# A change to a kernel

A Trainium2 kernel in raw Bass. Each change is traced through the code before it is run; then its result is given, and at the end why.

## The inputs

From the reference program:

~~~python
kernel_name = 'mk_prb_d1_jaxref_r4_10bb3b'
~~~

The reference program's inputs, by name, type and shape:

~~~text
L0_attn_x: float32 [1, 4096, 256]
L0_attn_W_in: float32 [256, 768]
L0_attn_b_in: float32 [768]
L0_attn_k0: float32 [1, 256, 128]
L0_attn_k1: float32 [1, 256, 128]
L0_attn_gamma: float32 [256]
L0_attn_beta: float32 [256]
L0_attn_W_out: float32 [256, 256]
L0_attn_b_out: float32 [256]
L0_ffn_w_gate: int32 [768, 256]
L0_ffn_w_up: int32 [768, 256]
L0_ffn_w_down: int32 [256, 768]
~~~

## The kernel

This version passes the check below. Parts that the changes do not touch are left out, as marked.

~~~python
from contextlib import ExitStack
import concourse.bass as bass
from concourse import mybir
P = 128
ALU = mybir.AluOpType
ACT = mybir.ActivationFunctionType
F32 = mybir.dt.float32
F16 = mybir.dt.float16
BF16 = mybir.dt.bfloat16
I32 = mybir.dt.int32
U32 = mybir.dt.uint32
AX = mybir.AxisListType
def hyena_ffn_kernel(nc, x, W_in, b_in, k0, k1, gamma, beta, W_out, b_out, w_gate, w_up, w_down, out):
    T, D = x.shape[1], x.shape[2]
    K = k0.shape[2]
    H = w_gate.shape[0]
    NB = T // P
    KD = D // P
    HB = H // P
    CG = 16
    CH = CG // 2
    NG = D // CG
    CR = 32
    NR = D // CR
    CUTS = (0, 4, 12, 20, 28, NB)
    NBATCH = len(CUTS) - 1
    PB = 8
    NPB = NB // PB
    CHUNK = 512
    TPC = CHUNK // P
    NCHUNK = T // CHUNK
    STEPS = NCHUNK * HB
    SG = STEPS // NG
    PAIRS = 3 * HB // 2
    W = 2 * K
    PER_V = D * 2 * W
    EPS = 1e-5
    TINY = 1e-30
    EXPONENT = 0x7F800000
    XN_MAX = 16.0
    TOP = 2.0 ** 15
    KTOP = 2.0 ** 8
    EXACT = 2048.0
# ... lines 44 to 47 left out
    taps_seq = nc.dram_tensor("taps_seq", [2 * PER_V + K], F16, kind="Internal").ap()
    with ExitStack() as ctx:
        def sb(name, shape, dt=F32):
            return ctx.enter_context(nc.sbuf_tensor(name, shape, dt))
        def sem(name):
            return ctx.enter_context(nc.semaphore(name))
        def bank(name):
            return ctx.enter_context(nc.psum_tensor(name, [P, 512], F32))
        res = sb("res", [P, NB, D])
        xT = sb("xT", [P, 4, T], F16)
# ... lines 58 to 62 left out
        wgu = sb("wgu", [P, 2, KD, 2 * H], F16)
        wd = sb("wd", [P, 2, HB, D], F16)
# ... lines 65 to 67 left out
        hhl = sb("hhl", [P, 3, 2, CHUNK], F16)
# ... lines 69 to 93 left out
        def borrow(name, flat, n):
            at[name] = at.get(name, 0) + n
            assert at[name] <= flat.shape[1]
            return flat[:, at[name] - n:at[name]]
# ... lines 98 to 118 left out
        bank_g, bank_u = bank("bank_g"), bank("bank_u")
        bank_d = [bank(f"bank_d{i}") for i in range(2)]
# ... lines 121 to 144 left out
        unit_ready, unit_tp, unit_h, unit_l = sem("unit_ready"), sem("unit_tp"), sem("unit_h"), sem("unit_l")
        proj_mm, proj_ev, vx_ready, vh_ready, vl_ready = (
            sem("proj_mm"), sem("proj_ev"), sem("vx_ready"), sem("vh_ready"), sem("vl_ready"))
        res_ready, bout_added = sem("res_ready"), sem("bout_added")
        band_loaded = [[sem(f"band_loaded{v}{h}") for h in range(2)] for v in range(2)]
        conv_mm = [sem(f"conv_mm{i}") for i in range(2)]
        y1_ready, y1h_ready, y1l_ready, y2_ready, ymax_ready = (
            sem("y1_ready"), sem("y1h_ready"), sem("y1l_ready"), sem("y2_ready"), sem("ymax_ready"))
        gate_mm, up_mm, sg_ready, h_ready, hh_ready, hl_ready, down_mm, folded = (
            sem("gate_mm"), sem("up_mm"), sem("sg_ready"), sem("h_ready"), sem("hh_ready"), sem("hl_ready"),
            sem("down_mm"), sem("folded"))
        wo_max, wo_tp, wo_rm, wo_all, wo_ready = sem("wo_max"), sem("wo_tp"), sem("wo_rm"), sem("wo_all"), sem("wo_ready")
        st_ready, ysc_ready, y_tp, yh_ready, yl_ready, out_mm, out_ready = (
            sem("st_ready"), sem("ysc_ready"), sem("y_tp"), sem("yh_ready"), sem("yl_ready"), sem("out_mm"), sem("out_ready"))
        out_stored = sem("out_stored")
        def c(i, n=1):
            return cst[:, i:i + n]
        C_MAX, C_REC, C_POW, C_SC = 0, 3, 6, 9
        C_GS, C_HS, C_FS, C_T = 12, 13, 14, 15
        C_OP, C_OM, C_OS = 16, 17, 18
        def col(ap, i):
            return ap[:, i:i + 1]
        def pair_src(q):
            if q < HB:
                return gu_int[:, 2 * q:2 * q + 2, :], c(C_SC + q // (HB // 2))
            j = q - HB
            return wd_int[:, :, j * D:(j + 1) * D], c(C_SC + 2)
        def pair_dst(q, e):
            if q < HB:
                return wgu[:, e, :, 2 * q * P:2 * (q + 1) * P]
            j = q - HB
            return wd[:, e, 2 * j:2 * j + 2, :]
        def batch_of(b):
            return max(m for m in range(NBATCH) if CUTS[m] <= b)
        def bank_after(G, j):
            if G >= NG - 2:
                return None
            where = {(0, 1): 0, (0, 2): 1, (1, 0): 2, (1, 1): 3}.get((G % 2, j))
            return None if where is None else NPB * (G // 2 + 1) + where
        block = ctx.enter_context(nc.Block())
        @block.sync
        def _(sp):
            for m in range(NBATCH):
                s = slice(CUTS[m], CUTS[m + 1])
                sp.dma_start(res[:, s, :], x_v[:, s, :]).then_inc(x_loaded[m], 16)
                if m == 1:
                    for h in range(KD):
                        sp.dma_start(kin[:, h, 0, :], k0[0, h * P:(h + 1) * P, :]).then_inc(k_loaded, 16)
                        sp.dma_start(kin[:, h, 1, :], k1[0, h * P:(h + 1) * P, :]).then_inc(k_loaded, 16)
            sp.dma_start(gu_int[:, 0:HB, :], w_gate.rearrange("(u p) d -> p u d", p=P)).then_inc(int_loaded, 16)
            sp.dma_start(gu_int[:, HB:2 * HB, :], w_up.rearrange("(u p) d -> p u d", p=P)).then_inc(int_loaded, 16)
            sp.dma_start(wd_int[:, :, :], w_down.rearrange("(a p) h -> p a h", p=P)).then_inc(int_loaded, 16)
            sp.dma_start(bout[:, :], bass.AP(b_out.tensor, b_out.offset, [[0, P], [1, D]])).then_inc(bout_loaded, 16)
            sp.dma_start(wout[:, :, :], W_out.rearrange("(k p) n -> p k n", p=P)).then_inc(wout_loaded, 16)
            sp.wait_ge(kpad_ready, 2)
            for h in range(KD):
                for v in range(2):
                    dst = bass.AP(taps_seq.tensor, taps_seq.offset + v * PER_V + h * P * 2 * W, [[2 * W, P], [1, 2 * W]])
                    sp.dma_start(dst, kpd[:, h, v, :, :].rearrange("p e w -> p (e w)")).then_inc(kpad_stored, 16)
            tail = bass.AP(taps_seq.tensor, taps_seq.offset + 2 * PER_V, [[K, 1], [1, K]])
            sp.dma_start(tail, kpd[0:1, 0, 0, 0, 0:K]).then_inc(kpad_stored, 16)
            sp.wait_ge(kpad_stored, 16 * 5)
            for G in range(NG):
                for v in range(2):
                    for h in range(2):
                        if G == 0 and v == 0:
                            sp.wait_ge(wql_ready, 2)
                        elif G == 0:
                            sp.wait_ge(unit_ready, HB)
                        else:
                            sp.wait_ge(conv_mm[v], 2 * (G - 1) + h + 1)
                        src = bass.AP(taps_seq.tensor, taps_seq.offset + v * PER_V + (G * CG + h * CH) * 2 * W, [[1, P], [1, CH * 2 * W]])
                        sp.dma_start(bands[:, v, h * CH:(h + 1) * CH, :, :].rearrange("p c e w -> p (c e w)"), src).then_inc(band_loaded[v][h], 16)
            SB = 4
            for i in range(NB // SB):
                sp.wait_ge(out_ready, SB * i + SB)
                sp.dma_start(out_v[:, SB * i:SB * (i + 1), :], res[:, SB * i:SB * (i + 1), :]).then_inc(out_stored, 16)
            sp.wait_ge(out_stored, 16 * (NB // SB))
        @block.tensor
        def _(pe):
            def mm(o, w, m, start, stop):
                return nc.tensor.matmul(o, w, m, start=start, stop=stop, skip_group_check=True)
            pe.wait_ge(consts_ready, 1)
# ... lines 228 to 232 left out
            def transpose_x(b):
                pe.wait_ge(xn_ready, b + 1)
                if b >= 3:
                    pe.wait_ge(xl_ready, b - 2)
                if b in CUTS:
                    s = slice(b, CUTS[batch_of(b) + 1])
                    pe.wait_ge(r2_ready, batch_of(b) + 1)
                    mm(x_bank[b % 3][:, D:D + s.stop - s.start], flip, r2[:, s], True, True)
                for k in range(KD):
                    last = nc.tensor.transpose(x_bank[b % 3][:, k * P:(k + 1) * P], xn[:, b % 4, k * P:(k + 1) * P], ident32[:, :])
                last.then_inc(x_tp, 1)
            def project_x1(b):
                pe.wait_ge(xr_ready, b + 1)
                if b >= 4 and b % 2 == 0:
                    pe.wait_ge(x1_ready, b - 2)
                o = bank_c[(b // 2) % 2][:, (b % 2) * D:(b % 2 + 1) * D]
                n = 0
                for e, f in ((0, 0), (1, 0), (0, 1)):
                    for k in range(KD):
                        last = mm(o, xr[:, b % 4, 2 * e + k, :], wq[:, f, k, D:2 * D], n == 0, n == 5)
                        n += 1
                last.then_inc(x1_mm, 1)
            def project(n, b):
                r = n // NPB
                o = bank_p[n % 2][:, (b % PB) * 2 * CR:(b % PB + 1) * 2 * CR].rearrange("p (i c) -> p i c", i=2)
                i = 0
                for e, f in ((0, 0), (1, 0), (0, 1)):
                    for k in range(KD):
                        w = wq[:, f, k, :].rearrange("p (i c) -> p i c", i=3)[:, 0:3:2, r * CR:(r + 1) * CR]
                        last = mm(o, xT[:, 2 * e + k, b * P:(b + 1) * P], w, i == 0, i == 5)
                        i += 1
                return last
            def project_bank(n):
                pe.wait_ge(proj_ev, n - 1)
                for b in range(PB * (n % NPB), PB * (n % NPB + 1)):
                    last = project(n, b)
                last.then_inc(proj_mm, 1)
            def transpose_pair(q):
                pe.wait_ge(unit_ready, q + 1)
                if q > 0:
                    pe.wait_ge(unit_l, q)
                for k in range(2):
                    for r in range(2):
                        last = nc.tensor.transpose(w_bank[:, (2 * k + r) * P:(2 * k + r + 1) * P], unit_f[:, r, k * P:(k + 1) * P], ident32[:, :])
                last.then_inc(unit_tp, 1)
            def beta_weights():
                pe.wait_ge(bbc_ready, 1)
                for i in range(2):
                    for k in range(KD):
                        last = mm(bank_p[i][:, 0:half], bbc[:, k, :], win[:, k, i * half:(i + 1) * half], k == 0, k == KD - 1)
                last.then_inc(beta_mm, 1)
            def scale_columns():
                pe.wait_ge(scl_ready, 1)
                for i in range(6):
                    last = mm(w_bank[:, i:i + 1], scl[:, i * P:(i + 1) * P], ident32[:, 0:1], True, True)
                last.then_inc(sdg_mm, 1)
            def first_stage(b):
                if b < NB:
                    transpose_x(b)
                if b == 2:
                    beta_weights()
                if b == 3:
                    scale_columns()
                if b == 4:
                    pe.wait_ge(wqh_ready, 2)
                    pe.wait_ge(wql_ready, 2)
                if b == 11:
                    pe.wait_ge(pm_ready, 1)
                    nc.tensor.transpose(w_bank[:, 0:P], pmw[:, :], ident32[:, :]).then_inc(pm_tp, 1)
                if b == 13:
                    pe.wait_ge(rm_ready, 1)
                    mm(w_bank[:, 0:4], ones[:, :], dgm[:, 0:4], True, True).then_inc(max_mm, 1)
                p = b - 4
                if p >= 0:
                    project_x1(p)
                    if p == 0:
                        pe.wait_ge(bin_ready, 1)
                    if p % PB == 0 and p // PB >= 2:
                        pe.wait_ge(proj_ev, p // PB - 1)
                    last = project(p // PB, p)
                    if p % PB == PB - 1:
                        last.then_inc(proj_mm, 1)
                if b >= 16 and b % 2 == 0 and (b - 16) // 2 < PAIRS:
                    transpose_pair((b - 16) // 2)
            def gate_up(n, general):
                h = n % HB
                tok = slice(n // HB * CHUNK, (n // HB + 1) * CHUNK)
                terms = [(0, 0), (1, 0)] + ([(0, 1)] if general else [])
                for o, u, free, done in ((bank_g, h, sg_ready, gate_mm), (bank_u, HB + h, h_ready, up_mm)):
                    if n > 0:
                        pe.wait_ge(free, n)
                    i = 0
                    for e, f in terms:
                        for k in range(KD):
                            last = mm(o[:, :], wgu[:, f, k, u * P:(u + 1) * P], xT[:, 2 * e + k, tok], i == 0, i == KD * len(terms) - 1)
                            i += 1
                    last.then_inc(done, 1)
            def down(n, general):
                h = n % HB
                pe.wait_ge(hh_ready, n + 1)
                pe.wait_ge(hl_ready, n + 1)
                if h == 0 and n > 0:
                    pe.wait_ge(folded, 2 * (n // HB))
                terms = [(0, 0), (1, 0)] + ([(0, 1)] if general else [])
                for t in range(TPC):
                    o = bank_d[t // 2][:, (t % 2) * D:(t % 2 + 1) * D]
                    for i, (e, f) in enumerate(terms):
                        last = mm(o, hhl[:, n % 3, e, t * P:(t + 1) * P], wd[:, f, h, :], h == 0 and i == 0 and t % 2 == 0,
                                  h == HB - 1 and i == len(terms) - 1)
                last.then_inc(down_mm, 1)
            def conv_channel(G, v, i):
                r, g = divmod(G, 2)
                if i % CH == 0:
                    pe.wait_ge(band_loaded[v][i // CH], 16 * (G + 1))
                if v == 0 and i == 0:
                    if g == 0:
                        pe.wait_ge(vh_ready, NPB * (r + 1))
                        pe.wait_ge(vl_ready, NPB * (r + 1))
                    if G > 0:
                        pe.wait_ge(y1_ready, G)
                    else:
                        pe.wait_ge(x1_ready, NB)
                if v == 1 and i == 0:
                    pe.wait_ge(y1h_ready, G + 1)
                    pe.wait_ge(y1l_ready, G + 1)
                    if G > 0:
                        pe.wait_ge(y2_ready, G)
                if v == 0:
                    hi, lo = (vhl[:, r % 2, e, g * CG + i, :] for e in range(2))
                else:
                    hi, lo = (y1hl[:, e, i, :] for e in range(2))
                o = bank_c[v][:, i * NB:(i + 1) * NB]
                T0 = [bands[:, v, i, f, (1 - v) * P:(2 - v) * P] for f in range(2)]
                T1 = [bands[:, v, i, f, v * P:(v + 1) * P] for f in range(2)]
                mm(o, T0[0], hi, True, False)
                mm(o, T0[0], lo, False, False)
                mm(o[:, 1:NB], T1[0], hi[:, 0:NB - 1], False, False)
                mm(o[:, 1:NB], T1[0], lo[:, 0:NB - 1], False, False)
                mm(o[:, 1:NB], T1[1], hi[:, 0:NB - 1], False, False)
                last = mm(o, T0[1], hi, False, True)
                if i % CH == CH - 1:
                    last.then_inc(conv_mm[v], 1)
            def convolve(G, v):
                for i in range(CG):
                    conv_channel(G, v, i)
            def ffn_step(n, general):
                gate_up(n, general)
                if n >= 2:
                    down(n - 2, general)
            def find_wo_max():
                pe.wait_ge(wo_max, 1)
                nc.tensor.transpose(bank_p[0][:, 0:P], pmw[:, :], ident32[:, :]).then_inc(wo_tp, 1)
            def spread_wo_max():
                pe.wait_ge(wo_rm, 1)
                mm(bank_p[0][:, 0:4], ones[:, :], dgm[:, 0:4], True, True).then_inc(wo_all, 1)
            def body(general):
                for b in range(FORK, NB + 4):
                    first_stage(b)
                pe.wait_ge(unit_h, PAIRS)
                pe.wait_ge(unit_l, PAIRS)
                for G in range(NG):
                    if G == NG - 2:
                        find_wo_max()
                    ffn_step(SG * G, general)
                    if G == NG - 2:
                        spread_wo_max()
                    if bank_after(G, 0) is not None:
                        project_bank(bank_after(G, 0))
                    convolve(G, 0)
                    ffn_step(SG * G + 1, general)
                    if bank_after(G, 1) is not None:
                        project_bank(bank_after(G, 1))
                    convolve(G, 1)
                    ffn_step(SG * G + 2, general)
                    if bank_after(G, 2) is not None:
                        project_bank(bank_after(G, 2))
                for n in (STEPS - 2, STEPS - 1):
                    down(n, general)
            FORK = 17
            for b in range(FORK):
                first_stage(b)
            pe.wait_ge(ffn_consts, 1)
            general = pe.value_load(flag[0:1, 0:1], min_val=0, max_val=1)
            with pe.If(general > 0):
                body(True)
            with pe.Else():
                body(False)
            def transpose_y(b):
                pe.wait_ge(ysc_ready, b + 1)
                if b >= 4:
                    pe.wait_ge(yl_ready, b - 3)
                for k in range(KD):
                    last = nc.tensor.transpose(y_bank[b % 4][:, k * P:(k + 1) * P], ysc[:, b % 4, k * P:(k + 1) * P], ident32[:, :])
                last.then_inc(y_tp, 1)
            def project_out(b):
                pe.wait_ge(yh_ready, b + 1)
                pe.wait_ge(yl_ready, b + 1)
                if b >= 4:
                    pe.wait_ge(out_ready, b - 3)
                elif b == 2:
                    pe.wait_ge(folded, 2 * NCHUNK)
                o = o_bank[b % 4][:, 0:D]
                n = 0
                for e, f in ((0, 0), (1, 0), (0, 1)):
                    for k in range(KD):
                        last = mm(o, yT[:, b % 4, 2 * e + k, :], wo[:, f, k, :], n == 0, n == 5)
                        n += 1
                last.then_inc(out_mm, 1)
            pe.wait_ge(wo_ready, 1)
            pe.wait_ge(y2_ready, NG)
            for b in range(NB + 2):
                if b < NB:
# ... lines 445 to 448 left out
        def _(act):
# ... lines 450 to 462 left out
            def normalise(b):
                if b in CUTS:
                    act.wait_ge(r_ready, batch_of(b) + 1)
                if b >= 4:
                    act.wait_ge(x_tp, b - 3)
                nc.scalar.activation(xn[:, b % 4, :], res[:, b, :], ACT.Identity, bias=col(nmr, b), scale=col(r1, b)).then_inc(xn_ready, 1)
            def round_x(b):
                act.wait_ge(x_tp, b + 1)
                nc.scalar.copy(xT[:, 0:KD, b * P:(b + 1) * P],
                               x_bank[b % 3][:, 0:D].rearrange("p (k t) -> p k t", k=KD)).then_inc(xh_ready, 1)
            def reverse_x(b):
                act.wait_ge(xl_ready, b + 1)
                if b >= 4:
                    act.wait_ge(x1_mm, b - 3)
                nc.scalar.copy(xr[:, b % 4, :, ::-1], xT[:, :, b * P:(b + 1) * P]).then_inc(xr_ready, 1)
            def round_v(n):
                r, m = divmod(n, NPB)
                act.wait_ge(vx_ready, n + 1)
                nc.scalar.copy(vhl[:, r % 2, 0, :, PB * m:PB * (m + 1)], vx[:, r % 2, 0, :, PB * m:PB * (m + 1)]).then_inc(vh_ready, 1)
            def round_pair(q):
                act.wait_ge(unit_tp, q + 1)
                nc.scalar.copy(pair_dst(q, 0), w_bank[:, :].rearrange("p (k t) -> p k t", k=2)).then_inc(unit_h, 1)
            normalise(0)
            normalise(1)
            for b in range(NB + 6):
# ... lines 488 to 495 left out
                if 0 <= b - 2 < NB:
                    reverse_x(b - 2)
                if b >= 17 and b % 2 == 1 and (b - 17) // 2 < PAIRS:
                    round_pair((b - 17) // 2)
                if b >= 13 and (b - 13) % PB == 0:
                    round_v((b - 13) // PB)
            def silu(n):
                act.wait_ge(gate_mm, n + 1)
                if n >= 2:
                    act.wait_ge(hl_ready, n - 1)
                nc.scalar.activation(sgh[:, n % 2, :], bank_g[:, :], ACT.Silu, scale=c(C_GS)).then_inc(sg_ready, 1)
            def round_h(n):
                act.wait_ge(h_ready, n + 1)
                if n >= 3:
                    act.wait_ge(down_mm, n - 2)
                nc.scalar.copy(hhl[:, n % 3, 0, :], sgh[:, n % 2, :]).then_inc(hh_ready, 1)
            def round_y1(G):
                act.wait_ge(y1_ready, G + 1)
                if G > 0:
                    act.wait_ge(conv_mm[1], 2 * G)
                nc.scalar.copy(y1hl[:, 0, :, :], y1f[:, :, :]).then_inc(y1h_ready, 1)
            def round_bank_after(G, j):
                if G >= 0 and bank_after(G, j) is not None:
                    round_v(bank_after(G, j))
            act.wait_ge(ffn_consts, 1)
            act.wait_ge(kpad_stored, 16 * 5)
            for G in range(NG):
                silu(SG * G)
                round_h(SG * G)
                round_bank_after(G - 1, 2)
                round_y1(G)
                silu(SG * G + 1)
                round_bank_after(G, 0)
                round_h(SG * G + 1)
                silu(SG * G + 2)
                round_bank_after(G, 1)
                round_h(SG * G + 2)
            def scale_y(b):
                if b >= 4:
                    act.wait_ge(y_tp, b - 3)
                nc.scalar.activation(ysc[:, b % 4, :], x1y2[:, :, b:b + 1].rearrange("p c o -> p (c o)"), ACT.Copy,
                                     scale=col(st[:, 0, :], b)).then_inc(ysc_ready, 1)
            def round_y(b):
                act.wait_ge(y_tp, b + 1)
                if b >= 4:
                    act.wait_ge(out_mm, b - 3)
                o = y_bank[b % 4][:, 0:D]
                nc.scalar.copy(yT[:, b % 4, 0:KD, :], o.rearrange("p (k t) -> p k t", k=KD)).then_inc(yh_ready, 1)
            act.wait_ge(st_ready, 1)
            for b in range(NB + 2):
# ... lines 546 to 550 left out
        def _(dve):
            chain = [0]
            def link(ins):
                chain[0] += 1
                ins.then_inc(dve_chain, 1)
                dve.wait_ge(dve_chain, chain[0])
            def power_of_two(dst, src, scale):
                link(nc.vector.tensor_scalar(dst, src, TINY, None, ALU.max))
                link(nc.vector.reciprocal(dst, dst))
                link(nc.vector.tensor_scalar(dst.bitcast(U32), dst.bitcast(U32), EXPONENT, None, ALU.bitwise_and))
                return nc.vector.tensor_scalar(dst, dst, scale, None, ALU.mult)
            def layernorm_stats(m):
                dve.wait_ge(x_loaded[m], 16)
                for b in range(CUTS[m], CUTS[m + 1]):
                    last = nc.vector.bn_stats(stats[:, b - CUTS[m], :], res[:, b, :])
                link(last)
                for b in range(CUTS[m], CUTS[m + 1]):
                    last = nc.vector.bn_aggr(mv[:, b, :], stats[:, b - CUTS[m], :])
                last.then_inc(stats_ready, 1)
            def split_x(b):
                dve.wait_ge(xh_ready, b + 1)
                if b in CUTS:
                    s = slice(b, CUTS[batch_of(b) + 1])
                    nc.vector.tensor_copy(r2r[:, s], x_bank[b % 3][:, D:D + s.stop - s.start]).then_inc(r2r_ready, 1)
                nc.vector.tensor_tensor(xT[:, KD:2 * KD, b * P:(b + 1) * P], x_bank[b % 3][:, 0:D].rearrange("p (k t) -> p k t", k=KD),
                                        xT[:, 0:KD, b * P:(b + 1) * P], ALU.subtract).then_inc(xl_ready, 1)
            def evict_x1(b):
                dve.wait_ge(x1_mm, b + 1 if b % 2 else b + 2)
                if b == 0:
                    dve.wait_ge(bias_ready, 1)
                if b in CUTS:
                    dve.wait_ge(r2r_ready, batch_of(b) + 1)
                o = bank_c[(b // 2) % 2][:, (b % 2) * D:(b % 2 + 1) * D]
                nc.vector.scalar_tensor_tensor(out=x1y2[:, :, b:b + 1].rearrange("p c o -> p (c o)"), in0=o, scalar=col(r2r, b),
                                               in1=bias[:, D:2 * D], op0=ALU.mult, op1=ALU.add).then_inc(x1_ready, 1)
            def scale_bank(n):
                r, m = divmod(n, NPB)
                dve.wait_ge(proj_mm, n + 1)
                blocks = slice(PB * m, PB * (m + 1))
                r2b = bass.AP(r2.tensor, r2.offset + PB * m, [r2.ap[0], [0, 2 * CR], [1, PB]])
                nc.vector.tensor_tensor(vx[:, r % 2, :, :, blocks].rearrange("p i c b -> p (i c) b"),
                                        bank_p[n % 2][:, :].rearrange("p (b c) -> p c b", b=PB), r2b, ALU.mult).then_inc(proj_ev, 1)
            def split_pair(q):
                dve.wait_ge(unit_h, q + 1)
                nc.vector.tensor_tensor(pair_dst(q, 1), w_bank[:, :].rearrange("p (k t) -> p k t", k=2), pair_dst(q, 0),
                                        ALU.subtract).then_inc(unit_l, 1)
# ... lines 597 to 609 left out
            def split_input_weights():
                for k in range(KD):
                    dve.wait_ge(wqh_ready, k + 1)
                    nc.vector.tensor_tensor(wq[:, 1, k, :], wgm[:, k, :], wq[:, 0, k, :], ALU.subtract).then_inc(wql_ready, 1)
            def input_bias():
                dve.wait_ge(beta_mm, 1)
                for i in range(2):
                    cols = slice(i * half, (i + 1) * half)
                    last = nc.vector.tensor_tensor(bin_row[:, cols], bank_p[i][:, 0:half], bin_row[:, cols], ALU.add)
                last.then_inc(bin_ready, 1)
# ... lines 620 to 654 left out
            for b in range(1, NB + 7):
# ... lines 656 to 682 left out
                if b >= 18 and b % 2 == 0 and (b - 18) // 2 < PAIRS:
                    split_pair((b - 18) // 2)
            def hidden(n):
                dve.wait_ge(sg_ready, n + 1)
                dve.wait_ge(up_mm, n + 1)
                nc.vector.scalar_tensor_tensor(out=sgh[:, n % 2, :], in0=bank_u[:, :], scalar=c(C_HS), in1=sgh[:, n % 2, :],
                                               op0=ALU.mult, op1=ALU.mult).then_inc(h_ready, 1)
            def split_h(n):
                dve.wait_ge(hh_ready, n + 1)
                nc.vector.tensor_tensor(hhl[:, n % 3, 1, :], sgh[:, n % 2, :], hhl[:, n % 3, 0, :], ALU.subtract).then_inc(hl_ready, 1)
            def fold(chunk):
                dve.wait_ge(down_mm, HB * (chunk + 1))
                dve.wait_ge(bout_added, TPC * (chunk + 1))
                for a in range(2):
                    tiles = res[:, TPC * chunk + 2 * a:TPC * chunk + 2 * a + 2, :].rearrange("p b d -> p (b d)")
                    nc.vector.scalar_tensor_tensor(out=tiles, in0=bank_d[a][:, :], scalar=c(C_FS), in1=tiles,
                                                   op0=ALU.mult, op1=ALU.add).then_inc(folded, 1)
            def gate_1(G):
                dve.wait_ge(conv_mm[0], 2 * (G + 1))
                nc.vector.scalar_tensor_tensor(out=y1f[:, :, :].rearrange("p c b -> p (c b)"), in0=bank_c[0][:, :], scalar=Y1_SCALE,
                                               in1=x1y2[:, G * CG:(G + 1) * CG, :].rearrange("p c b -> p (c b)"),
                                               op0=ALU.mult, op1=ALU.mult).then_inc(y1_ready, 1)
            def split_y1(G):
                dve.wait_ge(y1h_ready, G + 1)
                nc.vector.tensor_tensor(y1hl[:, 1, :, :], y1f[:, :, :], y1hl[:, 0, :, :], ALU.subtract).then_inc(y1l_ready, 1)
            def gate_2(G):
                r, g = divmod(G, 2)
                dve.wait_ge(conv_mm[1], 2 * (G + 1))
                nc.vector.tensor_tensor(x1y2[:, G * CG:(G + 1) * CG, :].rearrange("p c b -> p (c b)"), bank_c[1][:, :],
                                        vx[:, r % 2, 1, g * CG:(g + 1) * CG, :].rearrange("p c b -> p (c b)"), ALU.mult).then_inc(y2_ready, 1)
            def token_max(G):
                dve.wait_ge(y2_ready, G + 1)
                nc.vector.tensor_reduce(ymax[:, G, :], x1y2[:, G * CG:(G + 1) * CG, :].rearrange("p c b -> p b c"),
                                        AX.X, ALU.max, apply_absolute_value=True).then_inc(ymax_ready, 1)
            def scale_bank_after(G, j):
                if G >= 0 and bank_after(G, j) is not None:
                    scale_bank(bank_after(G, j))
            def output_weights():
                link(nc.vector.tensor_tensor(qch[:, :], sdg[:, 0:2], sdg[:, 2:4], ALU.mult))
                link(nc.vector.tensor_scalar(qch[:, :], qch[:, :], Y1_SCALE, None, ALU.mult))
                link(nc.vector.tensor_tensor(qch[:, :], qch[:, :], sdg[:, 4:6], ALU.mult))
                link(nc.vector.tensor_tensor(qch[:, :], qch[:, :], kmax[:, 1, :, 0], ALU.mult))
                link(nc.vector.tensor_tensor(qch[:, :], qch[:, :], kmax[:, 1, :, 1], ALU.mult))
                link(nc.vector.reciprocal(qch[:, :], qch[:, :]))
                dve.wait_ge(wout_loaded, 16)
                for k in range(KD):
                    last = nc.vector.tensor_scalar(wout[:, k, :], wout[:, k, :], col(qch, k), None, ALU.mult)
                link(last)
                nc.vector.tensor_reduce(pmw[:, 0:1], wout[:, :, :].rearrange("p k n -> p (k n)"), AX.X, ALU.max,
                                        apply_absolute_value=True).then_inc(wo_max, 1)
            def diagonal_of_maxima():
                dve.wait_ge(wo_tp, 1)
                link(nc.vector.tensor_reduce(c(C_T), bank_p[0][:, 0:P], AX.X, ALU.max))
                nc.vector.tensor_scalar(dgm[:, :], ident32[:, :], c(C_T), None, ALU.mult).then_inc(wo_rm, 1)
            def split_output_weights():
                dve.wait_ge(wo_all, 1)
                link(nc.vector.tensor_copy(c(C_OM), bank_p[0][:, 0:1]))
                link(power_of_two(c(C_OS), c(C_OM), TOP / 8))
                for k in range(KD):
                    last = nc.vector.tensor_scalar(wout[:, k, :], wout[:, k, :], c(C_OS), None, ALU.mult)
                link(last)
                link(nc.vector.tensor_copy(wo[:, 0, :, :], wout[:, :, :]))
                nc.vector.tensor_tensor(wo[:, 1, :, :], wout[:, :, :], wo[:, 0, :, :], ALU.subtract).then_inc(wo_ready, 1)
            for G in range(NG):
                scale_bank_after(G - 1, 2)
                if G == NG - 2:
                    diagonal_of_maxima()
                hidden(SG * G)
                scale_bank_after(G, 0)
                split_h(SG * G)
                gate_1(G)
                split_y1(G)
                hidden(SG * G + 1)
                split_h(SG * G + 1)
                if G >= 2 and G % 2 == 0:
                    fold(G // 2 - 1)
                scale_bank_after(G, 1)
                gate_2(G)
                token_max(G)
                hidden(SG * G + 2)
                if G == NG - 4:
                    output_weights()
                if G == NG - 2:
                    split_output_weights()
                split_h(SG * G + 2)
            dve.wait_ge(ymax_ready, NG)
            link(nc.vector.tensor_reduce(st[:, 2, :], ymax[:, :, :].rearrange("p g b -> p b g"), AX.X, ALU.max))
            link(power_of_two(st[:, 0, :], st[:, 2, :], TOP))
            nc.vector.tensor_scalar(st[:, 1, :], st[:, 0, :], c(C_OS), None, ALU.mult).then_inc(st_ready, 1)
            dve.wait_ge(st_ready, 1)
            link(nc.vector.reciprocal(st[:, 1, :], st[:, 1, :]))
            def split_y(b):
                dve.wait_ge(yh_ready, b + 1)
                o = y_bank[b % 4][:, 0:D]
                nc.vector.tensor_tensor(yT[:, b % 4, KD:2 * KD, :], o.rearrange("p (k t) -> p k t", k=KD), yT[:, b % 4, 0:KD, :],
                                        ALU.subtract).then_inc(yl_ready, 1)
            def finish(b):
                dve.wait_ge(out_mm, b + 1)
                o = o_bank[b % 4][:, 0:D]
                nc.vector.scalar_tensor_tensor(out=res[:, b, :], in0=o, scalar=col(st[:, 1, :], b), in1=res[:, b, :],
                                               op0=ALU.mult, op1=ALU.add).then_inc(out_ready, 1)
            for b in range(NB + 3):
                if b < NB:
                    split_y(b)
                if b == 1:
                    fold(NCHUNK - 1)
                    dve.wait_ge(folded, 2 * NCHUNK)
                if b >= 3:
                    finish(b - 3)
        @block.gpsimd
        def _(pool):
            chain = [0]
            def link(ins):
                chain[0] += 1
                ins.then_inc(pool_chain, 1)
                pool.wait_ge(pool_chain, chain[0])
# ... lines 799 to 809 left out
            def layernorm_scales(m):
# ... lines 811 to 821 left out
                nc.gpsimd.tensor_tensor(r2[:, s], ls0[:, s], half_power, ALU.pow).then_inc(r2_ready, 1)
            def add_bias(n):
                r, m = divmod(n, NPB)
                pool.wait_ge(proj_ev, n + 1)
                tile = vx[:, r % 2, :, :, PB * m:PB * (m + 1)]
                row = bias[:, :]
                off = bass.AP(row.tensor, row.offset + r * CR, [row.ap[0], [2 * D, 2], [1, CR], [0, PB]])
                nc.gpsimd.tensor_tensor(tile, tile, off, ALU.add).then_inc(vx_ready, 1)
            def split_v(n):
                r, m = divmod(n, NPB)
                blocks = slice(PB * m, PB * (m + 1))
                pool.wait_ge(vh_ready, n + 1)
                nc.gpsimd.tensor_tensor(vhl[:, r % 2, 1, :, blocks], vx[:, r % 2, 0, :, blocks], vhl[:, r % 2, 0, :, blocks],
                                        ALU.subtract).then_inc(vl_ready, 1)
            def pair(q):
                src, s = pair_src(q)
                if q > 0:
                    pool.wait_ge(unit_tp, q)
                nc.gpsimd.tensor_scalar(unit_f[:, :, :], src, s, None, ALU.mult).then_inc(unit_ready, 1)
            def taps():
                pool.wait_ge(kscale_ready, 1)
                for h in range(KD):
                    for v in range(2):
                        last = nc.gpsimd.tensor_scalar(kin[:, h, v, :], kin[:, h, v, :], kmax[:, 1, h, v:v + 1], None, ALU.mult)
                link(last)
                spans = ((kin[:, :, 0, ::-1], slice(P, 2 * P)), (kin[:, :, 1, :], slice(P - 1, 2 * P - 1)))
                for v, (taps, where) in enumerate(spans):
                    last = nc.gpsimd.tensor_copy(kpd[:, :, v, 0, where], taps)
                link(last)
                for v, (taps, where) in enumerate(spans):
                    nc.gpsimd.tensor_tensor(kpd[:, :, v, 1, where], taps, kpd[:, :, v, 0, where], ALU.subtract).then_inc(kpad_ready, 1)
            def residual(b):
                pool.wait_ge(xn_ready, b + 1)
                link(nc.gpsimd.tensor_scalar(res[:, b, :], res[:, b, :], col(r1p, b), col(nmr, b), ALU.mult, ALU.add))
                nc.gpsimd.tensor_tensor(res[:, b, :], res[:, b, :], bout[:, :], ALU.add).then_inc(bout_added, 1)
# ... lines 857 to 862 left out
            layernorm_scales(3)
            add_bias(0)
            layernorm_scales(4)
            pool.wait_ge(ffn_consts, 1)
            for q in range(PAIRS):
                if q == 3 or q == 7:
                    add_bias((q + 1) // 4)
                pair(q)
                if q in (1, 5):
                    split_v(q // 4)
            split_v(2)
            pool.wait_ge(bout_loaded, 16)
            residual(0)
            residual(1)
            add_bias(3)
            residual(2)
            residual(3)
            split_v(3)
            def bank_of(G, j):
                return bank_after(G, j) if G >= 0 else None
            for G in range(NG):
                late = bank_of(G - 1, 2)
                if late is not None:
                    add_bias(late)
                first = bank_of(G, 0)
                if first is not None:
                    add_bias(first)
                for n in (late, first):
                    if n is not None:
                        split_v(n)
                if G < NG - 2:
                    for i in range(2):
                        residual(TPC * (G // 2 + 1) + 2 * (G % 2) + i)
                second = bank_of(G, 1)
                if second is not None:
                    add_bias(second)
                    split_v(second)
_INS = ["L0_attn_x", "L0_attn_W_in", "L0_attn_b_in", "L0_attn_k0", "L0_attn_k1", "L0_attn_gamma", "L0_attn_beta",
        "L0_attn_W_out", "L0_attn_b_out", "L0_ffn_w_gate", "L0_ffn_w_up", "L0_ffn_w_down"]
def kernel(**inputs):
    import numpy as np
    import concourse.bacc as bacc
    from concourse.bass_utils import run_bass_kernel_spmd
    nc = bacc.Bacc("TRN2", target_bir_lowering=False, num_devices=1)
    arrays, args = {}, []
    for name in _INS:
        a = np.ascontiguousarray(inputs[name])
        arrays[f"in_{name}"] = a
        args.append(nc.dram_tensor(f"in_{name}", a.shape, mybir.dt.from_np(a.dtype), kind="ExternalInput").ap())
    out = nc.dram_tensor("out_0", arrays["in_L0_attn_x"].shape, F32, kind="ExternalOutput").ap()
    hyena_ffn_kernel(nc, *args, out)
    r = run_bass_kernel_spmd(nc, [arrays], core_ids=[0])
    return r.results[0]["out_0"]
~~~

## The check

Each version is built for the chip and then run in the instruction-level simulator with its race detector on. The run must end, and the outputs must be finite and agree with the reference within bounds. A version can fail by a data race, a semaphore race, a deadlock, NaN or inf, wrong values, a read of memory that it has not written, or a refusal by the build. The simulator fills memory that was never written with NaN and refuses most reads of bytes that still belong to an earlier tile.

## Change 1, to the kernel above

~~~diff
--- before.py
+++ after.py
@@ -176,11 +176,8 @@
             return wd[:, e, 2 * j:2 * j + 2, :]
         def batch_of(b):
             return max(m for m in range(NBATCH) if CUTS[m] <= b)
-        def bank_after(G, j):
-            if G >= NG - 2:
-                return None
-            where = {(0, 1): 0, (0, 2): 1, (1, 0): 2, (1, 1): 3}.get((G % 2, j))
-            return None if where is None else NPB * (G // 2 + 1) + where
+        def banks_of(G):
+            return None if G >= NG - 2 else NPB * (G // 2 + 1) + 2 * (G % 2)
         block = ctx.enter_context(nc.Block())
         @block.sync
         def _(sp):
@@ -262,11 +259,6 @@
                         last = mm(o, xT[:, 2 * e + k, b * P:(b + 1) * P], w, i == 0, i == 5)
                         i += 1
                 return last
-            def project_bank(n):
-                pe.wait_ge(proj_ev, n - 1)
-                for b in range(PB * (n % NPB), PB * (n % NPB + 1)):
-                    last = project(n, b)
-                last.then_inc(proj_mm, 1)
             def transpose_pair(q):
                 pe.wait_ge(unit_ready, q + 1)
                 if q > 0:
@@ -314,32 +306,59 @@
                         last.then_inc(proj_mm, 1)
                 if b >= 16 and b % 2 == 0 and (b - 16) // 2 < PAIRS:
                     transpose_pair((b - 16) // 2)
-            def gate_up(n, general):
+            def ffn_part(n, i, general):
                 h = n % HB
                 tok = slice(n // HB * CHUNK, (n // HB + 1) * CHUNK)
                 terms = [(0, 0), (1, 0)] + ([(0, 1)] if general else [])
-                for o, u, free, done in ((bank_g, h, sg_ready, gate_mm), (bank_u, HB + h, h_ready, up_mm)):
-                    if n > 0:
+                if i < 8:
+                    o, u, free, done = ((bank_g, h, sg_ready, gate_mm), (bank_u, HB + h, h_ready, up_mm))[i // 4]
+                    if i % 4 == 0 and n > 0:
                         pe.wait_ge(free, n)
-                    i = 0
-                    for e, f in terms:
-                        for k in range(KD):
-                            last = mm(o[:, :], wgu[:, f, k, u * P:(u + 1) * P], xT[:, 2 * e + k, tok], i == 0, i == KD * len(terms) - 1)
-                            i += 1
-                    last.then_inc(done, 1)
-            def down(n, general):
+                    steps = [(e, f, k) for e, f in terms for k in range(KD)]
+                    per = len(steps) / 4
+                    for j in range(int(i % 4 * per), int((i % 4 + 1) * per)):
+                        e, f, k = steps[j]
+                        last = mm(o[:, :], wgu[:, f, k, u * P:(u + 1) * P], xT[:, 2 * e + k, tok], j == 0, j == len(steps) - 1)
+                    if i % 4 == 3:
+                        last.then_inc(done, 1)
+                elif n >= 2:
+                    down_part(n - 2, i - 8, general)
+            def down_part(n, i, general):
                 h = n % HB
-                pe.wait_ge(hh_ready, n + 1)
-                pe.wait_ge(hl_ready, n + 1)
-                if h == 0 and n > 0:
-                    pe.wait_ge(folded, 2 * (n // HB))
+                if i == 0:
+                    pe.wait_ge(hh_ready, n + 1)
+                    pe.wait_ge(hl_ready, n + 1)
+                    if h == 0 and n > 0:
+                        pe.wait_ge(folded, 2 * (n // HB))
                 terms = [(0, 0), (1, 0)] + ([(0, 1)] if general else [])
-                for t in range(TPC):
-                    o = bank_d[t // 2][:, (t % 2) * D:(t % 2 + 1) * D]
-                    for i, (e, f) in enumerate(terms):
-                        last = mm(o, hhl[:, n % 3, e, t * P:(t + 1) * P], wd[:, f, h, :], h == 0 and i == 0 and t % 2 == 0,
-                                  h == HB - 1 and i == len(terms) - 1)
-                last.then_inc(down_mm, 1)
+                t = i // 2
+                o = bank_d[t // 2][:, (t % 2) * D:(t % 2 + 1) * D]
+                for j in ((0,) if i % 2 == 0 else range(1, len(terms))):
+                    e, f = terms[j]
+                    last = mm(o, hhl[:, n % 3, e, t * P:(t + 1) * P], wd[:, f, h, :], h == 0 and j == 0 and t % 2 == 0,
+                              h == HB - 1 and j == len(terms) - 1)
+                if i == 7:
+                    last.then_inc(down_mm, 1)
+            def ffn_step(n, general):
+                for i in range(16):
+                    ffn_part(n, i, general)
+            def convolve_beside(G, v, n, general):
+                for i in range(CG):
+                    conv_channel(G, v, i)
+                    if n < STEPS:
+                        ffn_part(n, i, general)
+                    elif n < STEPS + 2 and i >= 8:
+                        down_part(n - 2, i - 8, general)
+            def project_beside(banks, n, general):
+                for i in range(16):
+                    if banks is not None:
+                        m = banks + i // PB
+                        if i % PB == 0:
+                            pe.wait_ge(proj_ev, m - 1)
+                        last = project(m, PB * (m % NPB) + i % PB)
+                        if i % PB == PB - 1:
+                            last.then_inc(proj_mm, 1)
+                    ffn_part(n, i, general)
             def conv_channel(G, v, i):
                 r, g = divmod(G, 2)
                 if i % CH == 0:
@@ -372,14 +391,8 @@
                 last = mm(o, T0[1], hi, False, True)
                 if i % CH == CH - 1:
                     last.then_inc(conv_mm[v], 1)
-            def convolve(G, v):
-                for i in range(CG):
-                    conv_channel(G, v, i)
-            def ffn_step(n, general):
-                gate_up(n, general)
-                if n >= 2:
-                    down(n - 2, general)
             def find_wo_max():
+                pe.wait_ge(proj_ev, NPB * NR - 1)
                 pe.wait_ge(wo_max, 1)
                 nc.tensor.transpose(bank_p[0][:, 0:P], pmw[:, :], ident32[:, :]).then_inc(wo_tp, 1)
             def spread_wo_max():
@@ -390,24 +403,17 @@
                     first_stage(b)
                 pe.wait_ge(unit_h, PAIRS)
                 pe.wait_ge(unit_l, PAIRS)
+                ffn_step(0, general)
                 for G in range(NG):
                     if G == NG - 2:
                         find_wo_max()
-                    ffn_step(SG * G, general)
+                    convolve_beside(G, 0, SG * G + 1, general)
                     if G == NG - 2:
                         spread_wo_max()
-                    if bank_after(G, 0) is not None:
-                        project_bank(bank_after(G, 0))
-                    convolve(G, 0)
-                    ffn_step(SG * G + 1, general)
-                    if bank_after(G, 1) is not None:
-                        project_bank(bank_after(G, 1))
-                    convolve(G, 1)
-                    ffn_step(SG * G + 2, general)
-                    if bank_after(G, 2) is not None:
-                        project_bank(bank_after(G, 2))
-                for n in (STEPS - 2, STEPS - 1):
-                    down(n, general)
+                    project_beside(banks_of(G), SG * G + 2, general)
+                    convolve_beside(G, 1, SG * G + 3, general)
+                for i in range(8):
+                    down_part(STEPS - 1, i, general)
             FORK = 17
             for b in range(FORK):
                 first_stage(b)
@@ -514,22 +520,23 @@
                 if G > 0:
                     act.wait_ge(conv_mm[1], 2 * G)
                 nc.scalar.copy(y1hl[:, 0, :, :], y1f[:, :, :]).then_inc(y1h_ready, 1)
-            def round_bank_after(G, j):
-                if G >= 0 and bank_after(G, j) is not None:
-                    round_v(bank_after(G, j))
             act.wait_ge(ffn_consts, 1)
             act.wait_ge(kpad_stored, 16 * 5)
+            silu(0)
+            round_h(0)
             for G in range(NG):
-                silu(SG * G)
-                round_h(SG * G)
-                round_bank_after(G - 1, 2)
+                silu(SG * G + 1)
+                if G > 0 and banks_of(G - 1) is not None:
+                    round_v(banks_of(G - 1) + 1)
+                round_h(SG * G + 1)
                 round_y1(G)
-                silu(SG * G + 1)
-                round_bank_after(G, 0)
-                round_h(SG * G + 1)
                 silu(SG * G + 2)
-                round_bank_after(G, 1)
                 round_h(SG * G + 2)
+                if banks_of(G) is not None:
+                    round_v(banks_of(G))
+                if SG * G + 3 < STEPS:
+                    silu(SG * G + 3)
+                    round_h(SG * G + 3)
             def scale_y(b):
                 if b >= 4:
                     act.wait_ge(y_tp, b - 3)
@@ -714,9 +721,6 @@
                 dve.wait_ge(y2_ready, G + 1)
                 nc.vector.tensor_reduce(ymax[:, G, :], x1y2[:, G * CG:(G + 1) * CG, :].rearrange("p c b -> p b c"),
                                         AX.X, ALU.max, apply_absolute_value=True).then_inc(ymax_ready, 1)
-            def scale_bank_after(G, j):
-                if G >= 0 and bank_after(G, j) is not None:
-                    scale_bank(bank_after(G, j))
             def output_weights():
                 link(nc.vector.tensor_tensor(qch[:, :], sdg[:, 0:2], sdg[:, 2:4], ALU.mult))
                 link(nc.vector.tensor_scalar(qch[:, :], qch[:, :], Y1_SCALE, None, ALU.mult))
@@ -743,28 +747,32 @@
                 link(last)
                 link(nc.vector.tensor_copy(wo[:, 0, :, :], wout[:, :, :]))
                 nc.vector.tensor_tensor(wo[:, 1, :, :], wout[:, :, :], wo[:, 0, :, :], ALU.subtract).then_inc(wo_ready, 1)
+            hidden(0)
+            split_h(0)
             for G in range(NG):
-                scale_bank_after(G - 1, 2)
                 if G == NG - 2:
                     diagonal_of_maxima()
-                hidden(SG * G)
-                scale_bank_after(G, 0)
-                split_h(SG * G)
+                hidden(SG * G + 1)
+                split_h(SG * G + 1)
                 gate_1(G)
                 split_y1(G)
-                hidden(SG * G + 1)
-                split_h(SG * G + 1)
                 if G >= 2 and G % 2 == 0:
                     fold(G // 2 - 1)
-                scale_bank_after(G, 1)
-                gate_2(G)
-                token_max(G)
+                if banks_of(G) is not None:
+                    scale_bank(banks_of(G))
                 hidden(SG * G + 2)
+                split_h(SG * G + 2)
+                if banks_of(G) is not None:
+                    scale_bank(banks_of(G) + 1)
                 if G == NG - 4:
                     output_weights()
                 if G == NG - 2:
                     split_output_weights()
-                split_h(SG * G + 2)
+                if SG * G + 3 < STEPS:
+                    hidden(SG * G + 3)
+                    split_h(SG * G + 3)
+                gate_2(G)
+                token_max(G)
             dve.wait_ge(ymax_ready, NG)
             link(nc.vector.tensor_reduce(st[:, 2, :], ymax[:, :, :].rearrange("p g b -> p b g"), AX.X, ALU.max))
             link(power_of_two(st[:, 0, :], st[:, 2, :], TOP))
@@ -878,25 +886,14 @@
             residual(2)
             residual(3)
             split_v(3)
-            def bank_of(G, j):
-                return bank_after(G, j) if G >= 0 else None
             for G in range(NG):
-                late = bank_of(G - 1, 2)
-                if late is not None:
-                    add_bias(late)
-                first = bank_of(G, 0)
-                if first is not None:
-                    add_bias(first)
-                for n in (late, first):
-                    if n is not None:
-                        split_v(n)
-                if G < NG - 2:
+                if banks_of(G) is not None:
+                    add_bias(banks_of(G))
+                    split_v(banks_of(G))
                     for i in range(2):
                         residual(TPC * (G // 2 + 1) + 2 * (G % 2) + i)
-                second = bank_of(G, 1)
-                if second is not None:
-                    add_bias(second)
-                    split_v(second)
+                    add_bias(banks_of(G) + 1)
+                    split_v(banks_of(G) + 1)
 _INS = ["L0_attn_x", "L0_attn_W_in", "L0_attn_b_in", "L0_attn_k0", "L0_attn_k1", "L0_attn_gamma", "L0_attn_beta",
         "L0_attn_W_out", "L0_attn_b_out", "L0_ffn_w_gate", "L0_ffn_w_up", "L0_ffn_w_down"]
 def kernel(**inputs):
~~~

### Trace

1. The hunks in order.
   - `bank_after` becomes `banks_of(G)`, giving banks m and m+1 for each G < NG-2.
   - `project_bank` is removed, along with its `proj_ev` wait and its `proj_mm` increment.
   - `gate_up`/`down` become `ffn_part`/`down_part`, 16 slices on bank_g, bank_u and bank_d. `convolve_beside` and `project_beside` interleave those slices with bank_c and bank_p work.
   - `find_wo_max` gains `pe.wait_ge(proj_ev, NPB * NR - 1)`.
   - PE body: FFN step 0 comes first, then steps 3G+1, 3G+2 and 3G+3 per G.
   - ACT: `silu`/`round_h` shift by one step, and `round_v` moves.
   - DVE: `hidden`/`split_h` shift, and `scale_bank` and `gate_2` move.
   - Pool: two banks per G, each `add_bias` then `split_v`.

2. Sizes. `CUTS` ends 28, NB. NB is a multiple of PB = 8, and 16*NB columns fit one 512-column bank, so NB = 32, T = 4096 and NCHUNK = 8. Two D-wide halves fill a bank, so D = 256, KD = 2, NG = 16, NR = 8 and NPB = 4. The passing loops run steps SG*G to SG*G+2, so SG = 3, STEPS = 48 and HB = 6.

3. Does the slicing keep every matmul? For `general`, `steps` has 6 entries and `per` = 1.5. The ranges are 0-1, 1-3, 3-4 and 4-6, all six covered. Otherwise `per` = 1, with four single entries. Start is at j = 0 and stop at the last j, and the increment is at `i % 4 == 3`. In `down_part`, t = i // 2; even i does term 0 and odd i the rest, with `down_mm` at i = 7. The arithmetic is unchanged.

4. Do interleaved start flags damage open groups? The Trainium skill's PSUM page says a first matmul clears the bits of its whole bank on the quadrants it writes. The interleaved groups use bank_g or bank_u or bank_d, against bank_c or bank_p. These are eight separately named banks, so no open group loses its bits. Within bank_d, t = 0 starts and t = 1 overwrites on cleared bits, as before. Closed.

5. Are the projection banks covered? G=0 gives 4, 5; G=1 gives 6, 7; G=2 gives 8, 9; G=13 gives 30, 31. With banks 0-3 from the first stage, all 32 are made. `pe.wait_ge(proj_ev, m - 1)` means bank m-2, the earlier owner of that PSUM bank, is evicted. `find_wo_max` waits for 31, so bank 30 in bank_p[0] has been read. Closed.

6. First trip, G=0.
   - PE: step 0; conv(0,0) beside step 1; banks 4, 5 beside step 2; conv(0,1) beside step 3.
   - ACT: silu(0), round_h(0), silu(1), round_h(1), round_y1(0), silu(2), round_h(2), round_v(4), silu(3), round_h(3).
   - conv(0,0) waits `vh_ready` 4. The ACT first loop calls `round_v` at b = 13, 21, 29, 37, for n = 0 to 3, which gives 4.
   - round_v(4) needs `vx_ready` 5, from add_bias(4), from `proj_ev` 5. DVE runs scale_bank(4) before hidden(2), on `proj_mm` 5 posted at slice 7 of `project_beside`.
   - conv(0,1) waits y1h and y1l, from work that precedes it on ACT and DVE.
   G=0 gets through.

7. Second trip, G=1.
   - PE: conv(1,0) beside step 4. Here g = 1, so there is no `vh_ready` wait. Then banks 6, 7 beside step 5, and conv(1,1) beside step 6.
   - ACT: silu(4), round_v(5), round_h(4), round_y1(1), silu(5), round_h(5), round_v(6), silu(6), round_h(6).
   - silu(4) needs `gate_mm` 5, from slice 3 of step 4 on PE, which can run.
   - round_v(5) needs `vx_ready` 6, from add_bias(5), after scale_bank(5) late in DVE's G=0.
   At the end of G=1, `vh_ready` has counted n = 0 to 6, so it is 7.

8. Third trip, G=2: is `vh_ready` high enough for the next channel range?
   - PE enters `convolve_beside(2, 0, 7, general)`. At i = 0 it calls `conv_channel(2, 0, 0)` before `ffn_part(7, 0)`.
   - There r, g = 1, 0, so it runs `pe.wait_ge(vh_ready, NPB * (r + 1))`, a wait for 8. That needs round_v(7).
   - On ACT, the loop at G=2 begins with `silu(SG * G + 1)` = silu(7). Only afterwards comes `round_v(banks_of(G - 1) + 1)` = round_v(7).
   - silu(7) runs `act.wait_ge(gate_mm, n + 1)`, a wait for 8.
   - The eighth `gate_mm` increment is posted by `ffn_part(7, 3)`, which PE issues after conv_channel(2, 0, 3), behind the wait it is standing at.
   So PE waits for round_v(7) on ACT, and ACT waits for gate step 7 on PE.

9. Can another increment break the cycle? The only printed increment of `vh_ready` is in `round_v`, once per n, and the only printed one of `gate_mm` is at the end of a gate group. Step 6 before this loop has posted `gate_mm` 7, not 8. The Trainium skill's PSUM page gives ScalarE a strict FIFO queue, so round_v(7) cannot pass silu(7). PE likewise stands at its wait before any slice of step 7. The same wait asks for `vl_ready` 8, and split_v(7) on Pool waits for `vh_ready` 8 too, so it cannot help.

10. Why did the earlier order not meet this? There, `bank_after` put the fourth bank of a range at j = 1 of the odd G, and ACT called `round_bank_after(G, 1)` within that same G, before round_h(5). So `vh_ready` was 8 before any work of G=2. On ACT the new code rounds the second bank of each G in the next G. That is harmless after an even G, where bank 5 is wanted only at G=2, but not after an odd one. Does data timing affect it? No: both waits are fixed by program order.

11. Remaining places, briefly.
   - vx slots: scale_bank(8) at G=2 writes slot 0, whose last DVE reader gate_2(1) is covered by DVE's wait for `y2_ready` 2 in token_max(1), passed before. Fine.
   - vhl slot: the projections that feed `round_v` follow conv(2k-1, 0) on PE. Fine.
   - sgh and hhl keep their `hl_ready` and `down_mm` waits.
   - The tail: at G=15, conv(15,1) gets n = 48, so slices 8-15 do down(46), and the final loop does down(47). All 48 are done.
   - Left-out parts (column_scales, ffn_constants, part of layernorm_scales) increment neither of the two semaphores in the cycle.

12. Weighing. The arithmetic, bank use and buffer order found no fault. The cycle at G=2 is certain on every schedule and on both values of `flag`: PE at `vh_ready` 8, ACT at `gate_mm` 8. Nothing printed before it points to an earlier failure. The forecast is a deadlock with no output stored.

Verdict before the run: it deadlocks (chance of passing: 3 in 100).

### Result

The version deadlocked.

~~~text
DeadlockException: Deadlock detected!
simulate(): machine quiescent with 17 timeline(s) still parked — deadlock:
  core 0 I-13478: parked on SemWait { wait: SyncWait { sync_type: semaphore, id: 169, ant_name: Some("gate_mm"), wait_mode: sem_ge_imm, wait_value: Some(8), wait_reg: None }, receive_overhead_ns: 4 }
  core 0 I-14360: parked on SemWait { wait: SyncWait { sync_type: semaphore, id: 171, ant_name: Some("sg_ready"), wait_mode: sem_ge_imm, wait_value: Some(8), wait_reg: None }, receive_overhead_ns: 11 }
  core 0 I-15131: parked on SemWait { wait: SyncWait { sync_type: semaphore, id: 154, ant_name: Some("vh_ready"), wait_mode: sem_ge_imm, wait_value: Some(8), wait_reg: None }, receive_overhead_ns: 35 }
[cut]
~~~

## Trying a fix

Steps 8 and 9 found this: I-15131 is parked at `vh_ready` 8 and I-13478 at `gate_mm` 8, each needing what follows the other. The repair issues `round_v(7)` before `silu(7)`, likewise at every `G`; the printed message is cut.

~~~diff
--- before.py
+++ after.py
@@ -526,7 +526,7 @@
             round_h(0)
             for G in range(NG):
-                silu(SG * G + 1)
                 if G > 0 and banks_of(G - 1) is not None:
                     round_v(banks_of(G - 1) + 1)
+                silu(SG * G + 1)
                 round_h(SG * G + 1)
                 round_y1(G)
~~~

`round_v(7)` now needs only `vx_ready` 8, from `scale_bank(7)` and `add_bias(7)`, whose projection PE issues before `conv_channel(2, 0, 0)`. Pool's preceding `split_v(6)` needs `round_v(6)`, which ACT issued in G=1. The same order serves bank 31 at G=14. The new risk is ACT waiting there before the gate release, but nothing feeding it needs `silu(SG * G + 1)`. The tail and `fold` counts also close; buffers shared through left-out lines remain the chief doubt. Chance of passing: 90 in 100.

The patched version passed the check.

The run confirms that with `round_v(banks_of(G - 1) + 1)` ahead of `silu(SG * G + 1)` the kernel ends with accepted values; it was not run on a chip. This cures the cycle. It gives up letting that `silu` run ahead of the rounding. The try asked for this order at every `G`; breaking the cycle on ACT needs it only where G is even, and at odd G the old order could stay. A call after `round_h(SG * G + 3)` gives the same ACT order.

## Why change 1 failed

The rule comes from the code: a wait may not need an increment that its own engine must enable later. Before the change, `round_bank_after(G, 1)` issued the last `round_v` of a range within the odd G, ahead of any `silu` of the next G.

A chip would hang too (not run), since these are ordinary semaphore waits in program order.

The trace in hindsight. Step 8 decided it, and step 9 closed the ways out of the cycle. Step 10 says too much with "before any work of G=2": that holds for ACT's queue, but in the old code PE's gate matmuls of step 6 wait for `sg_ready` 6 from `silu(5)`, which ACT issued ahead of `round_v(7)`, so they could start earlier. Step 4's count of "eight separately named banks" rests on left-out declarations of bank_c and bank_p, which does not touch the cycle. Step 2's sizes are inferred and do enter it, through NPB = 4 and SG = 3; the parked values of 8 agree with them. The pass of the patched version settles, for the simulator, the doubts of steps 3, 5 and 11 about slicing, bank reuse and the tail, since those lines are unchanged there, though only for the branch that `flag` took in that run.

To carry over. When work is moved into a later trip of a loop on one engine, compare its place with the first wait on its result in the other engine's loop. Check that no instruction ahead of it on its own queue needs work issued behind that wait, in the trips where the wait actually rises (here even G).
